# A change to a kernel

A Trainium2 kernel in raw Bass. Each change is traced through the code before it is run; then its result is given, and at the end why.

## The inputs

From the reference program:

~~~python
kernel_name = 'mk_adaln_ffn_d1_seqx_r4_1817b6'
~~~

The reference program's inputs, by name, type and shape:

~~~text
x: float32 [8, 256, 1024]
itok_B_0_7: int32 [8]
L0_cond_W: float32 [1024, 1024]
L0_cond_Wr: float32 [8, 1024]
L0_cond_A: float32 [8, 16, 1024]
L0_cond_B: float32 [8, 1024, 16]
L0_ffn_weight: float32 [1024, 1024]
L0_ffn_bias: float32 [1024]
L0_ffn_centroids: float32 [64, 1024]
L0_ffn_assignments: int32 [1024]
~~~

## The kernel

This version passes the check below. Parts that the changes do not touch are left out, as marked.

~~~python
from contextlib import ExitStack
import concourse.bass as bass
from concourse import mybir
ALU = mybir.AluOpType
ACT = mybir.ActivationFunctionType
AX_X = mybir.AxisListType.X
F32 = mybir.dt.float32
F32R = mybir.dt.float32r
BF16 = mybir.dt.bfloat16
I32 = mybir.dt.int32
U32 = mybir.dt.uint32
P = 128
HALF = 512
LANG_BIAS = 5.0
SCALING = 2.0
THRESHOLD = 0.01
TEMPERATURE = 0.1
NB, S, D, O, FO = 8, 256, 1024, 1024, 1024
E, R, C = 8, 16, 64
ER = E * R
NT = NB * S // P
NPAIR = NT // 2
KD = D // P
KO = O // P
KG = KD + 1
KH = KD // 2
AW = ER + E
AWG = AW + C
A1 = (HALF - C) // 2
A2 = (HALF - A1) // 2
PIECES = 4
JP = KO // PIECES
NQ = 4
STEPS = [(0, 1), (1, 2), (2, 3), (3, 4), (4, 6), (6, 8)]
R11, R21, R22, T1, T2, T3, T4 = range(7)
S1, S2, S3, S4 = range(4)
ROUTER_STEPS = 11
SOFT_STEPS = 7
WARM_UP = 19
BANK_G = [3, 2]
BANK_AW = [0, 4]
BANK_HGT = 6
BANK_X, BANK_Y, BANK_V, BANK_W = range(4)
def adaln_ffn_kernel(nc, x, xt, ids, w9, wq, awt, v1, v2, bias, assign, out):
    x_t = x.rearrange("b s d -> (b s) d")
    out_t = out.rearrange("b s d -> (b s) d")
    with ExitStack() as ctx:
        def sb(name, shape, dt, stack=ctx):
            return stack.enter_context(nc.sbuf_tensor(name, shape, dt))
        def sb_split(name, shape, stack=ctx):
            with nc.sbuf_tensor(name + "_raw", shape, F32) as raw:
                pass
            return raw, sb(name + "_lo", shape, F32R, stack)
        def sem(name):
            return ctx.enter_context(nc.semaphore(name))
        ident = sb("ident", [P, P], F32)
        gb_hi = sb("gb_hi", [P, C], F32R)
        gb_lo = sb("gb_lo", [P, C], F32R)
        onehot_a = sb("onehot_a", [C, FO], BF16)
        iota8 = sb("iota8", [P, E], F32)
        pidx = sb("pidx", [P, 1], F32)
        lang_bias = sb("lang_bias", [P, NB, E], F32)
        ones_b = sb("ones_b", [P, P], BF16)
        hit_sum = sb("hit_sum", [P, 2, C], F32)
        hit_b = sb("hit_b", [P, 2, C], BF16)
        csel = sb("csel", [C, P], BF16)
        qsel = sb("qsel", [P, NT], F32)
        rl = sb("rl", [P, 2, E], F32)
        m8 = sb("m8", [P, 2, 8], F32)
        idx8 = sb("idx8", [P, 2, 8], U32)
        diff = sb("diff", [P, 2], F32)
        e2 = sb("e2", [P, 2], F32)
        den = sb("den", [P, 2], F32)
        wts = sb("wts", [P, 2, 2], F32)
        pick = sb("pick", [P, 2, 2, E], F32)
        gates = sb("gates", [P, 2, E], F32)
        hg = sb("hg", [P, 2, ER], F32)
        mx = sb("mx", [P, 2], F32)
        negb = sb("negb", [P, 2], F32)
        ex = sb("ex", [P, 2, C], F32)
        esum = sb("esum", [P, 2], F32)
        rsum = sb("rsum", [P, 2], F32)
        hits = sb("hits", [P, 2, C], F32)
        ids_raw = sb("ids_raw", [P, NB], I32)
        hgt_hi = sb("hgt_hi", [P, 2 * P], F32R)
        hgt_lo = sb("hgt_lo", [P, 2 * P], F32R)
        with ExitStack() as early:
            as_raw = sb("as_raw", [C, FO], I32, early)
            as_neg = sb("as_neg", [C, FO], F32, early)
        hgt_all = sb("hgt_all", [P, NT * P], F32)
        gop_raw, gop_lo = sb_split("gop", [P, 7, KH, HALF])
        gop_hi_r = sb("gop_hi_r", [P, 3, KH, HALF], F32R)
        with ExitStack() as first_sweep:
            vt1_raw, vt1_lo = sb_split("vt1", [P, KO, HALF], first_sweep)
            vt1_hi = sb("vt1_hi", [P, KO, HALF], F32R, first_sweep)
        gop_hi_t = sb("gop_hi_t", [P, 4, KH, HALF], F32R)
        gb3_raw, gb3_lo = sb_split("gb3", [P, 3, HALF])
        with ExitStack() as early:
            awt_raw = sb("awt_raw", [P, KD, AW], F32, early)
        gb3_hi = sb("gb3_hi", [P, 3, HALF], F32R)
        with ExitStack() as first_blocks:
            wq_raw, wq_lo = sb_split("wq", [P, KO, NQ * P], first_blocks)
            pad0 = sb("pad0", [P, KO * (4 * A2 - NQ * P)], F32, first_blocks)
            wq_hi = sb("wq_hi", [P, KO, NQ * P], F32R, first_blocks)
        with ExitStack() as sweeps:
            vt2_raw, vt2_lo = sb_split("vt2", [P, KO, 4 * A2], sweeps)
            vt2_hi = sb("vt2_hi", [P, KO, 4 * A2], F32R, sweeps)
            aw_hi = sb("aw_hi", [P, KD, AWG], F32R, sweeps)
            aw_lo = sb("aw_lo", [P, KD, AWG], F32R, sweeps)
            w_hi, w_lo, w_in_place = [], [], []
            for b in range(2):
                w_hi.append(sb(f"w{b}_hi", [P, KO, P], F32R, sweeps))
                raw, lo = sb_split(f"w{b}", [P, KO, P], sweeps)
                w_in_place.append(raw)
                w_lo.append(lo)
            xt_raw, xt_lo, wraw = [], [], []
            for b in range(2):
                raw, lo = sb_split(f"xt{b}", [P, KD, P], sweeps)
                xt_raw.append(raw)
                xt_lo.append(lo)
            with ExitStack() as early:
                wraw = [sb(f"wraw{b}", [P, KO, P], F32, early) for b in range(2)]
            xt_hi = [sb(f"xt{b}_hi", [P, KD, P], F32R, sweeps) for b in range(2)]
        sl_s_hi = sb("sl_s_hi", [P, 4, KH, P], F32R)
        sl_s_lo = sb("sl_s_lo", [P, 4, KH, P], F32R)
        u = sb("u", [P, 4, HALF], F32)
        nat = [[sb(f"nat{s}{c}", [P, D], F32) for c in range(2)] if s == 0 else
               [sb(f"nat{s}0", [P, D], F32)] for s in range(2)]
        bias_row = sb("bias_row", [P, FO], F32)
        mask_row = sb("mask_row", [P, FO], BF16)
        hgm_hi = [sb(f"hgm{b}_hi", [P, 2 * P], F32R) for b in range(2)]
        hgm_lo = [sb(f"hgm{b}_lo", [P, 2 * P], F32R) for b in range(2)]
        pad1 = sb("pad1", [P, 2 * KD * AWG - 1024 - 512 - 1024], F32)
        sl_a_hi = sb("sl_a_hi", [P, KD, P], F32R)
        sl_a_lo = sb("sl_a_lo", [P, KD, P], F32R)
        sl_22_hi = sb("sl_22_hi", [P, KH, P], F32R)
        sl_22_lo = sb("sl_22_lo", [P, KH, P], F32R)
        nat[1].append(sb("nat11", [P, D], F32))
        pad2 = sb("pad2", [P, 2, KD, P], F32)
        s_raw = sb("s_raw", [P, 4, KH, P], F32)
        ps = ctx.enter_context(nc.psum_tensor("ps", [P, 8, HALF], F32))
        def ps_aw(n):
            at = BANK_AW[n % 2]
            return ps[:, at:at + 2, :]
        ps_hgt = ps[:, BANK_HGT, 0:2 * P]
        wq_landed = [sem(f"wq_landed{p}") for p in range(len(STEPS))]
        wq_hi_done = sem("wq_hi_done")
        wq_split = sem("wq_split")
        v1_landed = [sem(f"v1_landed{p}") for p in range(len(STEPS))]
        v2_landed = [sem(f"v2_landed{p}") for p in range(PIECES)]
        v1_hi = sem("v1_hi")
        v1_split = sem("v1_split")
        v2_hi = sem("v2_hi")
        v2_split = sem("v2_split")
        awt_landed = sem("awt_landed")
        awt_hi = sem("awt_hi")
        awt_split = sem("awt_split")
        ids_landed = sem("ids_landed")
        assign_landed = sem("assign_landed")
        bias_landed = sem("bias_landed")
        w_landed = [sem(f"w_landed{b}") for b in range(2)]
        w_hi_done = sem("w_hi_done")
        w_split = sem("w_split")
        xt_landed = [sem(f"xt_landed{c}") for c in range(2)]
        xt_hi_done = [sem(f"xt_hi_done{c}") for c in range(2)]
        xt_split = [sem(f"xt_split{c}") for c in range(2)]
        nat_landed = [[sem(f"nat_landed{s}{c}") for c in range(2)] for s in range(2)]
        out_stored = [[sem(f"out_stored{s}{c}") for c in range(2)] for s in range(2)]
        const_ready = sem("const_ready")
        setup_step = sem("setup_step")
        g_ready = sem("g_ready")
        g_evicted = sem("g_evicted")
        cent_split = sem("cent_split")
        t_step = sem("t_step")
        t_made = sem("t_made")
        r_hi = sem("r_hi")
        t_hi = sem("t_hi")
        gop_split = sem("gop_split")
        gbd_made = sem("gbd_made")
        gb3_hi_done = sem("gb3_hi_done")
        gb3_split = sem("gb3_split")
        aw_ready = [sem(f"aw_ready{c}") for c in range(2)]
        router = sem("router")
        e2_ready = sem("e2_ready")
        gates_ready = sem("gates_ready")
        hg_ready = sem("hg_ready")
        hgt_ready = sem("hgt_ready")
        hgt_stored = sem("hgt_stored")
        hgt_hi_done = sem("hgt_hi_done")
        hgt_split = sem("hgt_split")
        logits_ready = sem("logits_ready")
        soft = sem("soft")
        exp_done = sem("exp_done")
        hit_ready = sem("hit_ready")
        count_ready = sem("count_ready")
        csel_ready = sem("csel_ready")
        mask_ready = sem("mask_ready")
        mask_done = sem("mask_done")
        bias_masked = sem("bias_masked")
        l1_used = sem("l1_used")
        l22_used = sem("l22_used")
        s_step = sem("s_step")
        s_made = sem("s_made")
        sa_hi = sem("sa_hi")
        sa_split = sem("sa_split")
        s22_hi = sem("s22_hi")
        s22_split = sem("s22_split")
        ss_hi = sem("ss_hi")
        ss_split = sem("ss_split")
        hgm_hi_done = sem("hgm_hi_done")
        hgm_split = sem("hgm_split")
        x_bank = sem("x_bank")
        y_bank = sem("y_bank")
        v_bank = sem("v_bank")
        w_bank = sem("w_bank")
        p1_kept = sem("p1_kept")
        u2_kept = sem("u2_kept")
        u3_kept = sem("u3_kept")
        p5_kept = sem("p5_kept")
        sum11 = sem("sum11")
        sum12 = sem("sum12")
        sum21 = sem("sum21")
        sum22 = sem("sum22")
        based = [sem(f"based{c}") for c in range(2)]
        masked = [sem(f"masked{c}") for c in range(2)]
        result = [sem(f"result{c}") for c in range(2)]
        block = ctx.enter_context(nc.Block())
        W9 = list(range(KG)) + list(range(1, KG)) + [0]
        def w_count(q):
            return q - NQ + 1
        def bank_of(m):
            return NQ + m if m < NQ else BANK_G[(m + 1) % 2]
        def blocks_before(q):
            return q + 1 if q < KG else KG + 2 * (q - KG) + 2
        def chunk_number(n, c):
            return KG + 2 * n + c + 1
        @block.sync
        def _(sp):
            def flat(tile):
                return tile.rearrange("p k t -> p (k t)")
            def load_w(q):
                b = q % 2
                if q <= KG:
                    if q >= NQ + 2:
                        sp.wait_ge(w_split, w_count(q - 2))
                    sp.dma_start(flat(wraw[b][:]), w9[W9[q]]).then_inc(w_landed[b], 16)
                else:
                    sp.wait_ge(g_ready, blocks_before(q - 2))
                    sp.dma_start(flat(w_in_place[b][:]), w9[W9[q]]).then_inc(w_landed[b], 16)
            def load_xt(c, tile):
                sp.dma_start(flat(xt_raw[c][:]), xt[tile]).then_inc(xt_landed[c], 16)
            def load_first(p):
                j0, j1 = STEPS[p]
                at = slice(j0 * HALF, j1 * HALF)
                sp.dma_start(flat(vt1_raw[:, j0:j1, :]), v1[:, at]).then_inc(v1_landed[p], 16)
                sp.dma_start(flat(wq_raw[:, j0:j1, :]), wq[:, at]).then_inc(wq_landed[p], 16)
            def load_v2(p):
                sp.dma_start(flat(vt2_raw[:, JP * p:JP * p + JP, :]), v2[p]).then_inc(v2_landed[p], 16)
            def load_nat(i, c):
                s = i % 2
                if i >= 2:
                    sp.wait_ge(out_stored[s][c], 16 * (i // 2))
                sp.dma_start(nat[s][c][:], x_t[(2 * i + c) * P:(2 * i + c + 1) * P, :]).then_inc(nat_landed[s][c], 16)
            def store(i, c):
                s = i % 2
                sp.wait_ge(result[c], i + 1)
                sp.dma_start(out_t[(2 * i + c) * P:(2 * i + c + 1) * P, :], nat[s][c][:]).then_inc(out_stored[s][c], 16)
            for p in range(len(STEPS)):
                load_first(p)
            load_w(4)
            load_w(5)
            sp.dma_start(flat(awt_raw[:]), awt).then_inc(awt_landed, 16)
            sp.dma_start(ids_raw[:], ids.partition_broadcast(P)).then_inc(ids_landed, 16)
            sp.dma_start(as_raw[:], assign.partition_broadcast(C)).then_inc(assign_landed, 16)
            load_w(6)
            load_w(7)
            sp.wait_ge(g_ready, NQ)
            for p in range(PIECES):
                load_v2(p)
            load_w(8)
            load_w(9)
            load_xt(0, 0)
            load_xt(1, 1)
            load_w(10)
            for n in range(1, NPAIR):
                sp.wait_ge(aw_ready[0], n)
                load_xt(0, 2 * n)
                load_w(n + KG + 1)
                sp.wait_ge(aw_ready[1], n)
                load_xt(1, 2 * n + 1)
            sp.wait_ge(aw_ready[0], NPAIR)
            load_xt(0, 0)
            sp.wait_ge(aw_ready[1], NPAIR)
            load_xt(1, 1)
            sp.dma_start(bias_row[:], bias.partition_broadcast(P)).then_inc(bias_landed, 16)
            sp.wait_ge(g_ready, blocks_before(2 * KG - 1))
            for i in range(2):
                for c in range(2):
                    load_nat(i, c)
            for i in range(NPAIR):
                if i + 1 < NPAIR:
                    sp.wait_ge(s_made, i + 1)
                    sp.wait_ge(sa_split, i + 1)
                    load_xt(0, 2 * i + 2)
                    sp.wait_ge(s22_split, i + 1)
                    load_xt(1, 2 * i + 3)
                if i >= 1:
                    store(i - 1, 0)
                    store(i - 1, 1)
                    if i + 1 < NPAIR:
                        load_nat(i + 1, 0)
                        load_nat(i + 1, 1)
            i = NPAIR - 1
            store(i, 1)
            sp.wait_ge(result[0], i + 1)
            at = slice(2 * i * P, (2 * i + 1) * P)
            sp.dma_start(out_t[at, 0:HALF], nat[i % 2][0][:, 0:HALF]).then_inc(out_stored[i % 2][0], 16)
            sp.wait_ge(result[0], i + 2)
            sp.dma_start(out_t[at, HALF:FO], nat[i % 2][0][:, HALF:FO]).then_inc(out_stored[i % 2][0], 16)
            for s in range(2):
                for c in range(2):
                    sp.wait_ge(out_stored[s][c], 16 * (NPAIR // 2 + (s == i % 2 and c == 0)))
        @block.gpsimd
        def _(pool):
            nc.gpsimd.memset(ident[:], 0.0).then_inc(const_ready, 1)
            pool.wait_ge(const_ready, 1)
            nc.gpsimd.affine_select(out=ident[:], in_=ident[:], compare_op=ALU.not_equal, fill=1.0, base=0,
                                    pattern=[[-1, P]], channel_multiplier=1).then_inc(const_ready, 1)
            nc.gpsimd.iota(iota8[:], [[1, E]], base=0, channel_multiplier=0,
                           allow_small_or_imprecise_dtypes=True).then_inc(const_ready, 1)
            nc.gpsimd.iota(pidx[:], [[0, 1]], base=0, channel_multiplier=1,
                           allow_small_or_imprecise_dtypes=True).then_inc(const_ready, 1)
            nc.gpsimd.memset(ones_b[:], 1.0).then_inc(const_ready, 1)
        def raw_of(kb, cols):
            at = slice(R11, T3 + 1, T3) if kb % 2 == 0 else slice(R21, R22 + 1)
            return gop_raw[:, at, kb // 2, cols]
        def chunk_cols(c):
            return slice(A1 + c * A2, A1 + (c + 1) * A2)
        @block.scalar
        def _(act):
            def copy(dst, src):
                return nc.scalar.activation(dst, src, ACT.Copy)
            def split_w(q):
                b = q % 2
                if q >= NQ + 2:
                    act.wait_ge(g_ready, blocks_before(q - 2))
                act.wait_ge(w_landed[b], 16 * ((q - NQ) // 2 + 1))
                copy(w_hi[b][:], (wraw if q <= KG else w_in_place)[b][:]).then_inc(w_hi_done, 1)
            def split_first(p):
                j = slice(*STEPS[p])
                act.wait_ge(v1_landed[p], 16)
                copy(vt1_hi[:, j, :], vt1_raw[:, j, :]).then_inc(v1_hi, 1)
                act.wait_ge(wq_landed[p], 16)
                copy(wq_hi[:, j, :], wq_raw[:, j, :]).then_inc(wq_hi_done, 1)
            def split_v2(p):
                act.wait_ge(v2_landed[p], 16)
                j = slice(JP * p, JP * p + JP)
                copy(vt2_hi[:, j, :], vt2_raw[:, j, :]).then_inc(v2_hi, 1)
            def r_part(jj, cols, number):
                act.wait_ge(g_evicted, number)
                copy(gop_hi_r[:, :, jj, cols], gop_raw[:, 0:3, jj, cols]).then_inc(r_hi, 1)
            def t_part(jj):
                act.wait_ge(t_made, KH + jj + 1)
                copy(gop_hi_t[:, :, jj, :], gop_raw[:, T1:T4 + 1, jj, :]).then_inc(t_hi, 1)
            for p in range(len(STEPS)):
                split_first(p)
            split_w(4)
            split_w(5)
            def split_x(c, n):
                act.wait_ge(xt_landed[c], 16 * (n + 1))
                if n == 0:
                    act.wait_ge(w_split, w_count(KD + c))
                else:
                    act.wait_ge(aw_ready[c], n)
                copy(xt_hi[c][:], xt_raw[c][:]).then_inc(xt_hi_done[c], 1)
            for m in range(KG):
                if m == KD:
                    split_x(0, 0)
                    split_x(1, 0)
                elif m >= NQ:
                    split_w(m + 2)
                act.wait_ge(g_ready, m + 1)
                src = ps[:, bank_of(m), :]
                halves = src[:, 0:2 * A1].rearrange("p (h f) -> p h f", h=2)
                copy(gb3_raw[:, 0:2, 0:A1] if m == 0 else raw_of(m - 1, slice(0, A1)), halves)
                copy(gb_hi[:] if m == 0 else aw_hi[:, m - 1, AW:AWG], src[:, 2 * A1:HALF]).then_inc(g_evicted, 1)
                if NQ <= m < NQ + PIECES:
                    split_v2(m - NQ)
                if m == 3:
                    act.wait_ge(awt_landed, 16)
                    copy(aw_hi[:, :, 0:AW], awt_raw[:]).then_inc(awt_hi, 1)
                if m == KD:
                    split_w(m + 2)
                if m >= 2 and m % 2 == 0:
                    r_part(m // 2 - 1, slice(0, A1), m + 1)
            def evict(n, c):
                act.wait_ge(g_ready, chunk_number(n, c))
                halves = ps[:, BANK_G[c], 0:2 * A2].rearrange("p (h f) -> p h f", h=2)
                copy(raw_of(n, chunk_cols(c)) if n < KD else gb3_raw[:, 0:2, chunk_cols(c)],
                     halves).then_inc(g_evicted, 1)
            def router_exp(n):
                act.wait_ge(router, ROUTER_STEPS * n + 4)
                nc.scalar.activation(e2[:], diff[:], ACT.Exp).then_inc(e2_ready, 1)
            def keep_hgt(n):
                act.wait_ge(hgt_ready, n + 1)
                if n == 0:
                    act.wait_ge(setup_step, 7)
                copy(hgt_all[:, 2 * n * P:(2 * n + 2) * P], ps_hgt).then_inc(hgt_stored, 1)
                if n >= 1:
                    act.wait_ge(logits_ready, n)
                copy(hgt_hi[:], ps_hgt).then_inc(hgt_hi_done, 1)
            def softmax_exp(n):
                act.wait_ge(soft, SOFT_STEPS * n + 2)
                if n >= 1:
                    act.wait_ge(soft, SOFT_STEPS * (n - 1) + 5)
                for c in range(2):
                    nc.scalar.activation(ex[:, c, :], ps_aw(n)[:, c, AW:AWG], ACT.Exp, bias=negb[:, c:c + 1],
                                         scale=1.0 / TEMPERATURE, accum_out=esum[:, c:c + 1]).then_inc(exp_done, 1)
            for n in range(NPAIR):
                if n >= 1:
                    split_x(0, n)
                    if n >= 2 and n % 2 == 0:
                        r_part(n // 2 - 1, slice(A1, HALF), chunk_number(n - 1, 1))
                    elif n >= 2:
                        t_part(n // 2 - 1)
# ... lines 426 to 434 left out
            def keep(dst, bank, i, free, kept):
                if i >= 1:
                    act.wait_ge(free, i)
                copy(u[:, dst, :], ps[:, 4 * (i % 2) + bank, :]).then_inc(kept, 1)
            def hi_a(i):
                act.wait_ge(xt_landed[0], 16 * (NPAIR + i + 1))
                if i == 0:
                    act.wait_ge(g_ready, blocks_before(2 * KG - 2))
                else:
                    act.wait_ge(l1_used, i)
                copy(sl_a_hi[:], xt_raw[0][:]).then_inc(sa_hi, 1)
            def hi_22(i):
                act.wait_ge(xt_landed[1], 16 * (NPAIR + i + 1))
                if i == 0:
                    act.wait_ge(g_ready, blocks_before(2 * KG - 1))
                else:
                    act.wait_ge(l22_used, i)
                copy(sl_22_hi[:], xt_raw[1][:, 1::2, :]).then_inc(s22_hi, 1)
            def hi_s(i):
                act.wait_ge(s_made, i + 1)
                if i == 0:
                    act.wait_ge(g_ready, blocks_before(2 * KG - 1))
                else:
                    act.wait_ge(w_bank, 2 * i)
                copy(sl_s_hi[:], s_raw[:]).then_inc(ss_hi, 1)
            def hi_hgm(i):
                if i == 0:
                    act.wait_ge(aw_ready[1], NPAIR)
                if i >= 2:
                    act.wait_ge(w_bank, 2 * (i - 1))
                copy(hgm_hi[i % 2][:], hgt_all[:, 2 * i * P:(2 * i + 2) * P]).then_inc(hgm_hi_done, 1)
            hi_a(0)
            r_part(KH - 1, slice(A1, HALF), chunk_number(KD - 1, 1))
            t_part(KH - 1)
            router_exp(NPAIR - 1)
            evict(KD, 0)
            hi_hgm(0)
            evict(KD, 1)
            keep_hgt(NPAIR - 1)
            hi_22(0)
            for i in range(NPAIR):
                hi_s(i)
                act.wait_ge(x_bank, 3 * i + 1)
                keep(0, BANK_X, i, result[0], p1_kept)
                if i == 0:
                    act.wait_ge(gbd_made, 1)
                    copy(gb3_hi[:], gb3_raw[:]).then_inc(gb3_hi_done, 1)
                    hi_a(1)
                    softmax_exp(NPAIR - 1)
                elif i + 1 < NPAIR:
                    hi_a(i + 1)
                    hi_22(i + 1)
                    hi_hgm(i + 1)
                act.wait_ge(x_bank, 3 * i + 2)
                keep(1, BANK_X, i, result[0], u2_kept)
                act.wait_ge(w_bank, 2 * i + 1)
                keep(3, BANK_W, i, result[1], p5_kept)
                if i == 0:
                    hi_22(1)
                    hi_hgm(1)
                act.wait_ge(x_bank, 3 * i + 3)
                keep(2, BANK_X, i, result[1], u3_kept)
                if i == 0:
                    act.wait_ge(mask_ready, 1)
                    copy(mask_row[:].rearrange("p (c f) -> p c f", c=2), ps[:, 6:8, :]).then_inc(mask_done, 1)
        @block.vector
        def _(dve):
            def rest(dst, src, hi):
                return nc.vector.tensor_tensor(dst, src, hi.bitcast(F32), ALU.subtract)
            def minus(dst, a, b):
                return nc.vector.tensor_tensor(dst, a, b, ALU.subtract)
            def split_w(q):
                b = q % 2
                dve.wait_ge(w_hi_done, w_count(q))
                rest(w_lo[b][:], (wraw if q <= KG else w_in_place)[b][:], w_hi[b][:]).then_inc(w_split, 1)
            def split_first(p):
                j = slice(*STEPS[p])
                dve.wait_ge(v1_hi, p + 1)
                rest(vt1_lo[:, j, :], vt1_raw[:, j, :], vt1_hi[:, j, :]).then_inc(v1_split, 1)
                dve.wait_ge(wq_hi_done, p + 1)
                rest(wq_lo[:, j, :], wq_raw[:, j, :], wq_hi[:, j, :]).then_inc(wq_split, 1)
            def split_v2(p):
                dve.wait_ge(v2_hi, p + 1)
                j = slice(JP * p, JP * p + JP)
                rest(vt2_lo[:, j, :], vt2_raw[:, j, :], vt2_hi[:, j, :]).then_inc(v2_split, 1)
            def t_sums(k, jj, cols, number):
                g = gop_raw[:, :, jj, cols]
                dve.wait_ge(g_evicted, number)
                minus(g[:, T1, :], g[:, T3, :], g[:, R11, :]).then_inc(t_step, 1)
                dve.wait_ge(t_step, 3 * k + 1)
                minus(g[:, T3, :], g[:, R22, :], g[:, T3, :]).then_inc(t_step, 1)
                minus(g[:, T2, :], g[:, R22, :], g[:, T1, :]).then_inc(t_step, 1)
                dve.wait_ge(t_step, 3 * k + 3)
                minus(g[:, T4, :], g[:, T2, :], g[:, R21, :]).then_inc(t_made, 1)
            def r_rest(k, jj, cols):
                dve.wait_ge(t_made, k + 1)
                dve.wait_ge(r_hi, k + 1)
                rest(gop_lo[:, 0:3, jj, cols], gop_raw[:, 0:3, jj, cols], gop_hi_r[:, :, jj, cols]).then_inc(gop_split, 1)
            def t_rest(jj):
                dve.wait_ge(t_hi, jj + 1)
                rest(gop_lo[:, T1:T4 + 1, jj, :], gop_raw[:, T1:T4 + 1, jj, :], gop_hi_t[:, :, jj, :]).then_inc(gop_split, 1)
            for p in range(len(STEPS)):
                split_first(p)
            split_w(4)
            split_w(5)
            def split_x(c, n):
                dve.wait_ge(xt_hi_done[c], n + 1)
                rest(xt_lo[c][:], xt_raw[c][:], xt_hi[c][:]).then_inc(xt_split[c], 1)
            def set_up():
                dve.wait_ge(const_ready, 5)
                dve.wait_ge(ids_landed, 16)
                dve.wait_ge(assign_landed, 16)
                nc.vector.memset(hit_sum[:], 0.0).then_inc(setup_step, 1)
                nc.vector.tensor_tensor(lang_bias[:], ids_raw[:].unsqueeze(2).broadcast_to([P, NB, E]),
                                        iota8[:].unsqueeze(1).broadcast_to([P, NB, E]),
                                        ALU.is_equal).then_inc(setup_step, 1)
                nc.vector.tensor_scalar(as_neg[:], as_raw[:], 0.0, float(C), ALU.is_lt, ALU.mult).then_inc(setup_step, 1)
                dve.wait_ge(setup_step, 3)
                nc.vector.tensor_scalar(lang_bias[:], lang_bias[:], LANG_BIAS, None, ALU.mult).then_inc(setup_step, 1)
                nc.vector.tensor_tensor(as_neg[:], as_raw[:], as_neg[:], ALU.add).then_inc(setup_step, 1)
                dve.wait_ge(setup_step, 5)
                nc.vector.tensor_scalar(as_neg[:], as_neg[:], 0.0, float(C - 1), ALU.max, ALU.min).then_inc(setup_step, 1)
                dve.wait_ge(setup_step, 6)
                nc.vector.tensor_scalar(onehot_a[:], as_neg[:], pidx[0:C, :], None, ALU.is_equal).then_inc(setup_step, 1)
            for m in range(KG):
                if m == KD:
                    split_x(0, 0)
                    split_x(1, 0)
                elif m >= NQ:
                    split_w(m + 2)
                dve.wait_ge(g_evicted, m + 1)
                cent = ps[:, bank_of(m), 2 * A1:HALF]
                if m == 0:
                    rest(gb_lo[:], cent, gb_hi[:]).then_inc(cent_split, 1)
                else:
                    rest(aw_lo[:, m - 1, AW:AWG], cent, aw_hi[:, m - 1, AW:AWG]).then_inc(cent_split, 1)
                if NQ <= m < NQ + PIECES:
                    split_v2(m - NQ)
# ... lines 573 to 618 left out
            def split_hgt(n):
                dve.wait_ge(hgt_hi_done, n + 1)
                rest(hgt_lo[:], hgt_all[:, 2 * n * P:(2 * n + 2) * P], hgt_hi[:]).then_inc(hgt_split, 1)
            def softmax_max(n):
                base = SOFT_STEPS * n
                dve.wait_ge(logits_ready, n + 1)
                nc.vector.tensor_reduce(mx[:], ps_aw(n)[:, :, AW:AWG], AX_X, ALU.max).then_inc(soft, 1)
                dve.wait_ge(soft, base + 1)
                nc.vector.tensor_scalar(negb[:], mx[:], -1.0 / TEMPERATURE, None, ALU.mult).then_inc(soft, 1)
            def softmax_hits(n):
                base = SOFT_STEPS * n
                dve.wait_ge(exp_done, 2 * n + 2)
                nc.vector.reciprocal(rsum[:], esum[:]).then_inc(soft, 1)
                dve.wait_ge(soft, base + 3)
                for c in range(2):
                    nc.vector.tensor_scalar(hits[:, c, :], ex[:, c, :], rsum[:, c:c + 1], THRESHOLD,
                                            ALU.mult, ALU.is_gt).then_inc(soft, 1)
                dve.wait_ge(soft, base + 5)
                nc.vector.tensor_reduce(qsel[:, 2 * n:2 * n + 2], hits[:], AX_X, ALU.max).then_inc(soft, 1)
                nc.vector.tensor_tensor(hit_sum[:], hit_sum[:], hits[:], ALU.add).then_inc(soft, 1)
            for n in range(1, NPAIR):
# ... lines 640 to 642 left out
                if n >= 2 and n % 2 == 0:
                    t_sums(KH + jj, jj, slice(A1, HALF), chunk_number(n - 1, 1))
                    r_rest(KH + jj, jj, slice(A1, HALF))
                elif n >= 2:
                    t_rest(jj)
# ... lines 648 to 652 left out
            def s_sums(i):
                for c in range(2):
                    dve.wait_ge(xt_landed[c], 16 * (NPAIR + i + 1))
                if i >= 1:
                    dve.wait_ge(ss_split, i)
                else:
                    for c in range(2):
                        dve.wait_ge(aw_ready[c], NPAIR)
# ... lines 661 to 668 left out
            def rest_a(i):
                dve.wait_ge(sa_hi, i + 1)
                rest(sl_a_lo[:], xt_raw[0][:], sl_a_hi[:]).then_inc(sa_split, 1)
            def rest_22(i):
                dve.wait_ge(s22_hi, i + 1)
                rest(sl_22_lo[:], xt_raw[1][:, 1::2, :], sl_22_hi[:]).then_inc(s22_split, 1)
            def rest_s(i):
                dve.wait_ge(ss_hi, i + 1)
                rest(sl_s_lo[:], s_raw[:], sl_s_hi[:]).then_inc(ss_split, 1)
            def rest_hgm(i):
                dve.wait_ge(hgm_hi_done, i + 1)
                rest(hgm_lo[i % 2][:], hgt_all[:, 2 * i * P:(2 * i + 2) * P], hgm_hi[i % 2][:]).then_inc(hgm_split, 1)
            t_sums(2 * KH - 1, KH - 1, slice(A1, HALF), chunk_number(KD - 1, 1))
            r_rest(2 * KH - 1, KH - 1, slice(A1, HALF))
            rest_a(0)
            route(NPAIR - 1)
# ... lines 685 to 694 left out
            def bank(i, b):
                return ps[:, 4 * (i % 2) + b, :]
            def add11(i):
                dve.wait_ge(y_bank, i + 1)
                dve.wait_ge(p1_kept, i + 1)
                nc.vector.tensor_tensor(u[:, 0, :], bank(i, BANK_Y), u[:, 0, :], ALU.add).then_inc(sum11, 1)
            def add12(i):
                dve.wait_ge(w_bank, 2 * i + 2)
                dve.wait_ge(u2_kept, i + 1)
                nc.vector.tensor_tensor(u[:, 1, :], bank(i, BANK_W), u[:, 1, :], ALU.add).then_inc(sum12, 1)
            def add22(i):
                dve.wait_ge(p5_kept, i + 1)
                dve.wait_ge(u3_kept, i + 1)
                nc.vector.tensor_tensor(u[:, 3, :], bank(i, BANK_X), u[:, 3, :], ALU.add).then_inc(sum22, 1)
            def add21(i):
                dve.wait_ge(v_bank, i + 1)
                dve.wait_ge(u3_kept, i + 1)
                minus(u[:, 2, :], u[:, 2, :], bank(i, BANK_V)).then_inc(sum21, 1)
            def base(i, c, cols=slice(0, FO)):
                at = nat[i % 2][c][:, cols]
                dve.wait_ge(nat_landed[i % 2][c], 16 * (i // 2 + 1))
                nc.vector.scalar_tensor_tensor(out=at, in0=bias_row[:, cols], scalar=qsel[:, 2 * i + c:2 * i + c + 1],
                                               in1=at, op0=ALU.mult, op1=ALU.add).then_inc(based[c], 1)
            def mask(i, c):
                w = u[:, 2 * c:2 * c + 2, :].rearrange("p h f -> p (h f)")
                first, second = (sum11, sum12) if c == 0 else (sum21, sum22)
                dve.wait_ge(first, i + 1)
                dve.wait_ge(second, i + 1)
                nc.vector.scalar_tensor_tensor(out=w, in0=w, scalar=qsel[:, 2 * i + c:2 * i + c + 1], in1=mask_row[:],
                                               op0=ALU.mult, op1=ALU.mult).then_inc(masked[c], 1)
            def finish(i, c):
                w = u[:, 2 * c:2 * c + 2, :].rearrange("p h f -> p (h f)")
                at = nat[i % 2][c][:]
                dve.wait_ge(masked[c], i + 1)
                dve.wait_ge(based[c], i + 1)
                nc.vector.tensor_tensor(at, w, at, ALU.add).then_inc(result[c], 1)
            softmax_max(NPAIR - 1)
            s_sums(1)
# ... lines 733 to 748 left out
            for i in range(1, NPAIR):
                if i == 1:
                    base(0, 0)
                    mask(0, 0)
                    finish(0, 0)
                    rest_s(1)
                    base(0, 1)
                    mask(0, 1)
                    finish(0, 1)
                else:
                    add22(i - 1)
                    add21(i - 1)
                    base(i - 1, 1)
                    mask(i - 1, 1)
                    add12(i - 1)
                    base(i - 1, 0)
                    mask(i - 1, 0)
                    finish(i - 1, 1)
                    finish(i - 1, 0)
                    rest_s(i)
                if i + 1 < NPAIR:
                    s_sums(i + 1)
                add11(i)
                if i + 1 < NPAIR:
                    rest_a(i + 1)
                    rest_22(i + 1)
                    rest_hgm(i + 1)
            i = NPAIR - 1
            f1, f2 = slice(0, HALF), slice(HALF, FO)
            at = nat[i % 2][0]
            def mask_last(h, cols, done):
                dve.wait_ge(done, i + 1)
                nc.vector.scalar_tensor_tensor(out=u[:, h, :], in0=u[:, h, :], scalar=qsel[:, 2 * i:2 * i + 1],
                                               in1=mask_row[:, cols], op0=ALU.mult, op1=ALU.mult).then_inc(masked[0], 1)
            def finish_last(h, cols):
                dve.wait_ge(masked[0], i + 1 + h)
                dve.wait_ge(based[0], i + 1)
                nc.vector.tensor_tensor(at[:, cols], u[:, h, :], at[:, cols], ALU.add).then_inc(result[0], 1)
            base(i, 0)
            mask_last(0, f1, sum11)
            base(i, 1)
            finish_last(0, f1)
            add22(i)
            add21(i)
            mask(i, 1)
            finish(i, 1)
            add12(i)
            mask_last(1, f2, sum12)
            finish_last(1, f2)
        @block.tensor
        def _(pe):
            def three(dst, l_hi, l_lo, r_hi, r_lo, start, stop):
                nc.tensor.matmul(dst, l_hi, r_hi, start=start, stop=False, skip_group_check=True)
                nc.tensor.matmul(dst, l_hi, r_lo, start=False, stop=False, skip_group_check=True)
                return nc.tensor.matmul(dst, l_lo, r_hi, start=False, stop=stop, skip_group_check=True)
            pe.wait_ge(const_ready, 2)
            for _ in range(WARM_UP):
                nc.tensor.transpose(ps[:, 0, 0:P], ident[:], ident[:])
            def first(m, left, j, right, start=False, stop=False):
                return nc.tensor.matmul(ps[:, bank_of(m), :], left[:, j, m * P:(m + 1) * P], right[:, j, :],
                                        start=start, stop=stop, skip_group_check=True)
            pe.wait_ge(v1_hi, 1)
            pe.wait_ge(wq_hi_done, 1)
            for m in range(NQ):
                first(m, wq_hi, 0, vt1_hi, start=True)
            pe.wait_ge(v1_split, 1)
            for m in range(NQ):
                first(m, wq_hi, 0, vt1_lo)
            pe.wait_ge(wq_split, 1)
            for m in range(NQ):
                first(m, wq_lo, 0, vt1_hi)
            for p in range(1, len(STEPS)):
                pe.wait_ge(v1_split, p + 1)
                pe.wait_ge(wq_split, p + 1)
                for m in range(NQ):
                    for j in range(*STEPS[p]):
                        first(m, wq_hi, j, vt1_hi)
                        first(m, wq_hi, j, vt1_lo)
                        last = first(m, wq_lo, j, vt1_hi, stop=j == KO - 1)
                    if p == len(STEPS) - 1:
                        last.then_inc(g_ready, 1)
            for m in range(NQ, KG):
                b = m % 2
                if m >= NQ + 2:
                    pe.wait_ge(cent_split, m - 1)
                pe.wait_ge(w_split, w_count(m))
                for j in range(KO):
                    last = three(ps[:, bank_of(m), :], w_hi[b][:, j, :], w_lo[b][:, j, :], vt1_hi[:, j, :], vt1_lo[:, j, :],
                                 j == 0, j == KO - 1)
                last.then_inc(g_ready, 1)
            def chunk(n, c):
                q = KG + n
                b = q % 2
                if c == 0:
                    pe.wait_ge(w_split, w_count(q))
                if n == 0:
                    pe.wait_ge(cent_split, KD + c)
                    pe.wait_ge(v2_split, PIECES)
                else:
                    pe.wait_ge(g_evicted, chunk_number(n - 1, c))
                cols = slice(2 * A2 * c, 2 * A2 * (c + 1))
                for j in range(KO):
                    last = three(ps[:, BANK_G[c], 0:2 * A2], w_hi[b][:, j, :], w_lo[b][:, j, :], vt2_hi[:, j, cols],
                                 vt2_lo[:, j, cols], j == 0, j == KO - 1)
                last.then_inc(g_ready, 1)
            def token_product(c, n):
                pe.wait_ge(xt_split[c], n + 1)
                if n == 0:
                    pe.wait_ge(awt_split, 1)
                    pe.wait_ge(cent_split, KG)
                if n >= 2:
                    pe.wait_ge(exp_done, 2 * n - 2)
                for k in range(KD):
                    last = three(ps_aw(n)[:, c, 0:AWG], xt_hi[c][:, k, :], xt_lo[c][:, k, :], aw_hi[:, k, :],
                                 aw_lo[:, k, :], k == 0, k == KD - 1)
                last.then_inc(aw_ready[c], 1)
            def turn_hg(n):
                pe.wait_ge(hg_ready, n + 1)
                if n >= 1:
                    pe.wait_ge(hgt_hi_done, n)
                for c in range(2):
                    last = nc.tensor.transpose(ps_hgt[:, c * P:(c + 1) * P], hg[:, c, :], ident[:])
                last.then_inc(hgt_ready, 1)
            def lora_logits(n):
                pe.wait_ge(hgt_split, n + 1)
                for c in range(2):
                    t = slice(c * P, (c + 1) * P)
                    last = three(ps_aw(n)[:, c, AW:AWG], hgt_hi[:, t], hgt_lo[:, t], gb_hi[:], gb_lo[:], False, True)
                last.then_inc(logits_ready, 1)
# ... lines 878 to 889 left out
            def right(op):
                return (gop_hi_r, op) if op <= R22 else (gop_hi_t, op - T1)
            def product(i, bank, left, op, start, stop=True):
                hi, at = right(op)
                dst = ps[:, 4 * (i % 2) + bank, :]
                for k in range(KH):
                    l_hi, l_lo = left(k)
                    last = three(dst, l_hi, l_lo, hi[:, at, k, :], gop_lo[:, op, k, :], start and k == 0,
                                 stop and k == KH - 1)
                return last
            def lora(i, bank, c, half):
                t = slice(c * P, (c + 1) * P)
                return three(ps[:, 4 * (i % 2) + bank, :], hgm_hi[i % 2][:, t], hgm_lo[i % 2][:, t],
                             gb3_hi[:, half, :], gb3_lo[:, half, :], False, True)
            def l11(k):
                return sl_a_hi[:, 2 * k, :], sl_a_lo[:, 2 * k, :]
            def l12(k):
                return sl_a_hi[:, 2 * k + 1, :], sl_a_lo[:, 2 * k + 1, :]
            def l22(k):
                return sl_22_hi[:, k, :], sl_22_lo[:, k, :]
            def s_of(s):
                return lambda k: (sl_s_hi[:, s, k, :], sl_s_lo[:, s, k, :])
            def hit_counts():
                pe.wait_ge(hit_ready, 1)
                for c in range(2):
                    last = nc.tensor.matmul(ps[0:C, 7, 0:P], hit_b[:, c, :], ones_b[:], start=(c == 0), stop=(c == 1))
                last.then_inc(count_ready, 1)
            def column_mask():
                pe.wait_ge(csel_ready, 1)
                for c in range(2):
                    last = nc.tensor.matmul(ps[:, 6 + c, :], csel[:], onehot_a[:, c * HALF:(c + 1) * HALF],
                                            start=True, stop=True)
                last.then_inc(mask_ready, 1)
            def lora11(i):
                pe.wait_ge(hgm_split, i + 1)
                lora(i, BANK_Y, 0, 0).then_inc(y_bank, 1)
            def lora21(i):
                lora(i, BANK_V, 1, 2).then_inc(v_bank, 1)
# ... lines 928 to 973 left out
_INS = ["x", "xt", "itok_B_0_7", "w9", "wq", "awt", "v1", "v2", "L0_ffn_bias", "L0_ffn_assignments"]
def laid_out(x, A, Wr, W, B, V, cent):
# ... lines 976 to 980 left out
    def turned(v):
        v = v.reshape(v.shape[0], PIECES, JP, P).transpose(1, 3, 2, 0)
        return v.reshape(PIECES, P, -1)
    def both(lo, hi):
        return [V[lo:hi], V[HALF + lo:HALF + hi]]
    v1 = turned(np.concatenate(both(0, A1) + [cent], 0)).transpose(1, 0, 2).reshape(P, KO * HALF)
    v2 = turned(np.concatenate(both(A1, A1 + A2) + both(A1 + A2, HALF), 0))
    w9 = np.concatenate([b, w], 0)
    wq = w9[0:NQ].reshape(NQ, P, KO, P).transpose(1, 2, 0, 3).reshape(P, KO * NQ * P)
    return {"xt": xt, "w9": w9, "wq": wq, "awt": awt, "v1": v1, "v2": v2}
def kernel(**inputs):
    import numpy as np
# ... lines 993 to 999 left out
    for name in _INS:
        a = np.ascontiguousarray(given[name])
        arrays[f"in_{name}"] = a
        args.append(nc.dram_tensor(f"in_{name}", a.shape, mybir.dt.from_np(a.dtype), kind="ExternalInput").ap())
    shape = given["x"].shape
    out = nc.dram_tensor("out_0", shape, F32, kind="ExternalOutput").ap()
# ... lines 1006 to 1009 left out
~~~

## The check

Each version is built for the chip and then run in the instruction-level simulator with its race detector on. The run must end, and the outputs must be finite and agree with the reference within bounds. A version can fail by a data race, a semaphore race, a deadlock, NaN or inf, wrong values, a read of memory that it has not written, or a refusal by the build. The simulator fills memory that was never written with NaN and refuses most reads of bytes that still belong to an earlier tile.

## Change 1, to the kernel above

~~~diff
--- before.py
+++ after.py
@@ -31,6 +31,7 @@
 PIECES = 4
 JP = KO // PIECES
 NQ = 4
+ACT_LOADS = 2
 STEPS = [(0, 1), (1, 2), (2, 3), (3, 4), (4, 6), (6, 8)]
 R11, R21, R22, T1, T2, T3, T4 = range(7)
 S1, S2, S3, S4 = range(4)
@@ -253,7 +254,8 @@
                 j0, j1 = STEPS[p]
                 at = slice(j0 * HALF, j1 * HALF)
                 sp.dma_start(flat(vt1_raw[:, j0:j1, :]), v1[:, at]).then_inc(v1_landed[p], 16)
-                sp.dma_start(flat(wq_raw[:, j0:j1, :]), wq[:, at]).then_inc(wq_landed[p], 16)
+                if p >= ACT_LOADS:
+                    sp.dma_start(flat(wq_raw[:, j0:j1, :]), wq[:, at]).then_inc(wq_landed[p], 16)
             def load_v2(p):
                 sp.dma_start(flat(vt2_raw[:, JP * p:JP * p + JP, :]), v2[p]).then_inc(v2_landed[p], 16)
             def load_nat(i, c):
@@ -350,8 +352,9 @@
                 j = slice(*STEPS[p])
                 act.wait_ge(v1_landed[p], 16)
                 copy(vt1_hi[:, j, :], vt1_raw[:, j, :]).then_inc(v1_hi, 1)
-                act.wait_ge(wq_landed[p], 16)
-                copy(wq_hi[:, j, :], wq_raw[:, j, :]).then_inc(wq_hi_done, 1)
+                if p >= 1:
+                    act.wait_ge(wq_landed[p], 16)
+                    copy(wq_hi[:, j, :], wq_raw[:, j, :]).then_inc(wq_hi_done, 1)
             def split_v2(p):
                 act.wait_ge(v2_landed[p], 16)
                 j = slice(JP * p, JP * p + JP)
@@ -362,6 +365,10 @@
             def t_part(jj):
                 act.wait_ge(t_made, KH + jj + 1)
                 copy(gop_hi_t[:, :, jj, :], gop_raw[:, T1:T4 + 1, jj, :]).then_inc(t_hi, 1)
+            for p in range(ACT_LOADS):
+                j0, j1 = STEPS[p]
+                nc.scalar.dma_start(wq_raw[:, j0:j1, :].rearrange("p j t -> p (j t)"),
+                                    wq[:, j0 * HALF:j1 * HALF]).then_inc(wq_landed[p], 16)
             for p in range(len(STEPS)):
                 split_first(p)
             split_w(4)
@@ -509,6 +516,9 @@
                 rest(w_lo[b][:], (wraw if q <= KG else w_in_place)[b][:], w_hi[b][:]).then_inc(w_split, 1)
             def split_first(p):
                 j = slice(*STEPS[p])
+                if p == 0:
+                    dve.wait_ge(wq_landed[0], 16)
+                    nc.vector.tensor_copy(wq_hi[:, j, :], wq_raw[:, j, :]).then_inc(wq_hi_done, 1)
                 dve.wait_ge(v1_hi, p + 1)
                 rest(vt1_lo[:, j, :], vt1_raw[:, j, :], vt1_hi[:, j, :]).then_inc(v1_split, 1)
                 dve.wait_ge(wq_hi_done, p + 1)
~~~

### Trace

1. Hunks in order.
 - `ACT_LOADS = 2` is a new constant.
 - `load_first` on SP issues the `wq_raw` load only for p >= 2. It touches `wq_raw` and `wq_landed[0]`, `wq_landed[1]`.
 - Scalar `split_first` skips the `wq_hi` copy, its wait on `wq_landed[0]` and its increment of `wq_hi_done` for p = 0.
 - Scalar stream: two DMAs of `wq_raw` pieces 0 and 1 are placed first, incrementing `wq_landed[0]` and `wq_landed[1]` by 16.
 - Vector `split_first`, p = 0: it waits for `wq_landed[0]`, does a `tensor_copy` of `wq_raw` into `wq_hi` at j = 0, and increments `wq_hi_done` by 1.

2. Are the moved loads complete? STEPS[0] = (0, 1) gives DRAM columns 0:512 and STEPS[1] = (1, 2) gives 512:1024. SP now does p = 2..5, covering j = 2..8. The SBUF side is [128, 1, 512] flattened to [128, 512], with NQ * P = 512, and the DRAM side is [128, 512] of fp32. Each `wq_landed[p]` still receives exactly one increment of 16. A plain fp32 copy without a cast, issued from ACT, is HWDGE and legal. All 8 pieces are loaded once, so nothing in `wq_raw` stays unwritten.

3. Do the ACT loads conflict with other users of those bytes? `wq_raw` shares its bytes with `wq_lo`, through `sb_split`, and later with the second-sweep tiles that take the freed space. The first write over piece 0 is `rest(wq_lo...)` on Vector. It comes after `dve.wait_ge(wq_landed[0], 16)` and, for piece 1, after ACT's copy, which waited on `wq_landed[1]`. SP's `load_v2` waits for `g_ready` >= 4, which PE increments only after all six `wq_split` steps. The chain covers both DMAs.

4. Is the DMA at the head of the ACT stream able to block anything? It has no wait in front of it. ACT then enters `split_first(0)`, waiting on `v1_landed[0]` from SP. No cycle appears here.

5. Is the new operand pair legal on Vector? The source is fp32 [128, 1, 512] in SBUF and the destination is F32R in SBUF with the same shape. A copy or cast is a Vector operation, and both tiles start at partition 0. The old copy also wrote an F32R tile, from ACT. Whether both engines round to F32R bit for bit alike is not stated in the Trainium skill, but `wq_lo` is computed as raw minus the actual `wq_hi`, so a rounding difference would be absorbed in the remainder. No value fault is visible.

6. Who increments `wq_hi_done` now? Before the change, ACT did all six in program order, so count p + 1 meant pieces 0..p. Now Vector does one (piece 0) and ACT does five (pieces 1..5). The total is still 6, so the last wait, `dve.wait_ge(wq_hi_done, 6)`, can be met. The question is whether count 1 still means piece 0.

7. ACT's path to its first increment: `act.wait_ge(v1_landed[0], 16)`, copy `vt1_hi` piece 0, increment `v1_hi`; then `act.wait_ge(v1_landed[1], 16)`, copy `vt1_hi` piece 1; then `act.wait_ge(wq_landed[1], 16)`, copy `wq_hi` j = 1, increment `wq_hi_done`. None of these waits is on anything Vector produces. `wq_landed[1]` belongs to a different DMA from `wq_landed[0]`, and completion is not FIFO per issuing engine according to the Trainium skill's DMA page. Vector's path is `dve.wait_ge(wq_landed[0], 16)` and then the copy. The two increments are therefore concurrent: either may be first.

8. Who waits with a value that either can meet? PE has `pe.wait_ge(v1_hi, 1)` and `pe.wait_ge(wq_hi_done, 1)`, and then `first(m, wq_hi, 0, vt1_hi, start=True)` for m = 0..3, which reads `wq_hi[:, 0, :]`. If ACT's piece 1 increment arrives first, the value is 1 and PE proceeds while Vector's copy of j = 0 may be unfinished. `v1_hi` >= 1 is an ACT event for `vt1_hi` and says nothing about Vector. PE waits on `v1_split` and `wq_split` only after this first group of four matmuls. Nothing printed closes this.

9. Vector's own wait for p = 0: after the copy it does `dve.wait_ge(v1_hi, 1)`, `rest(vt1_lo...)`, then `dve.wait_ge(wq_hi_done, 1)` and `rest(wq_lo...)`, which reads `wq_hi` j = 0. This wait too can be met by ACT's increment. The intervening `rest(vt1_lo)` makes a stale read less likely physically, but the wait is still ambiguous, and the earlier semaphore contract is gone.

10. For p = 1: `dve.wait_ge(wq_hi_done, 2)`. Two increments come from {Vector piece 0, ACT piece 1, ACT piece 2}. ACT piece 2 could arrive before Vector's own copy only if that copy were still unfinished, yet Vector has passed `wq_hi_done` >= 1, which itself proves only one of them. With the last piece, value 6 needs all increments, so the ambiguity disappears at the end. In PE's later loops, the waits are `v1_split` and `wq_split`, both incremented by Vector alone, so those counts keep their meaning.

11. How likely is the bad order in simulated time? Vector's copy needs only the first ACT DMA. ACT's increment needs two `vt1` copies, the second DMA and a `wq` copy. In the usual timing Vector comes first, and the numbers come out right. So wrong values are unlikely; the fault would be reported by the race analysis, which looks at ordering rather than the timing of one run.

12. Is a deadlock possible instead? Vector waits on `wq_landed[0]` (ACT's first instruction), then `v1_hi` >= 1 (ACT's first copy), then its own increment. ACT's later waits on Vector, such as `w_split` in `split_x`, come well after `split_first`. No cycle exists.

13. Weighing. Loads, operand shapes and aliasing close. The finding is `wq_hi_done`, incremented by two engines that nothing orders, with `pe.wait_ge(wq_hi_done, 1)` satisfiable by ACT's piece 1 increment as well as Vector's piece 0 increment. This ambiguity exists on every schedule and sits at the first matmul. The consequent data race on `wq_hi[:, 0, :]` between Vector's write and PE's read has the same root. The defect lies in a wait that different increments can meet, so a semaphore race is the expected first report, with the data race as the nearest alternative. The lines left out come later in the streams and do not bear on it.

Verdict before the run: it fails with a semaphore race (chance of passing: 7 in 100).

### Result

The version failed with a semaphore race.

~~~text
SemaphoreRace: Activation (I-252) increments semaphore 106:wq_hi_done from 1 to 2 and is not ordered after DVE (I-723)'s wait for it >= 1, which can be met by DVE (I-719) (incremented it to 1) and also by this update: on hardware the wait may pass after either.
~~~

## Trying a fix

Step 9 found this wait: DVE I-723 waits for `wq_hi_done` (106) >= 1, meant for DVE I-719's piece 0 copy; Activation I-252 is ACT's piece 1 increment. Step 8's PE wait shares the slip. Vector's piece needs its own semaphore; ACT's remaining counts then become p.

~~~diff
--- before.py
+++ after.py
@@ -147,4 +147,5 @@
         wq_landed = [sem(f"wq_landed{p}") for p in range(len(STEPS))]
         wq_hi_done = sem("wq_hi_done")
+        wq0_hi_done = sem("wq0_hi_done")
         wq_split = sem("wq_split")
         v1_landed = [sem(f"v1_landed{p}") for p in range(len(STEPS))]
@@ -519,8 +520,11 @@
                 if p == 0:
                     dve.wait_ge(wq_landed[0], 16)
-                    nc.vector.tensor_copy(wq_hi[:, j, :], wq_raw[:, j, :]).then_inc(wq_hi_done, 1)
+                    nc.vector.tensor_copy(wq_hi[:, j, :], wq_raw[:, j, :]).then_inc(wq0_hi_done, 1)
                 dve.wait_ge(v1_hi, p + 1)
                 rest(vt1_lo[:, j, :], vt1_raw[:, j, :], vt1_hi[:, j, :]).then_inc(v1_split, 1)
-                dve.wait_ge(wq_hi_done, p + 1)
+                if p == 0:
+                    dve.wait_ge(wq0_hi_done, 1)
+                else:
+                    dve.wait_ge(wq_hi_done, p)
                 rest(wq_lo[:, j, :], wq_raw[:, j, :], wq_hi[:, j, :]).then_inc(wq_split, 1)
             def split_v2(p):
@@ -819,5 +823,5 @@
                                         start=start, stop=stop, skip_group_check=True)
             pe.wait_ge(v1_hi, 1)
-            pe.wait_ge(wq_hi_done, 1)
+            pe.wait_ge(wq0_hi_done, 1)
             for m in range(NQ):
                 first(m, wq_hi, 0, vt1_hi, start=True)
~~~

`wq0_hi_done` gets only Vector's one increment, and both piece 0 readers wait for it. `wq_hi_done` gets only ACT's five, so count p covers pieces 1..p and its last wait, for 5, can be met. One semaphore more should fit. The remaining risks are a left-out use of the old count, which is unlikely, and a fault in the new DMAs or in Vector's F32R copy that the first report hid. Chance of passing: 93 in 100.

The patched version passed the check.

The run confirms that one semaphore per incrementing engine satisfies the check; the patched version was not run on a chip. The patch cures the fault: Vector keeps the piece 0 copy, ACT keeps its loads, and no engine waits for more than it needs. It gives up one more semaphore and nothing of the change. The waits that could be met by the wrong increment, Vector's and PE's, are mended; the run did not test the two edits apart.

## Why change 1 failed

For a wait for at least a count, an increment that the wait did not count is safe when it is ordered after that wait, or after the increments that the wait counted. The checker's message states the first half. Before the change one engine raised `wq_hi_done` in program order, so ACT's later increments followed the one counted.

A chip could be harmed (not run). In the failing version `pe.wait_ge(wq_hi_done, 1)` can pass on ACT's piece 1 while `wq_hi[:, 0, :]` is unwritten. For the Vector pair alone harm is less likely, since `rest(vt1_lo...)` stands between.

The trace in hindsight. The forecast before the first run was right. Steps 6 to 8 decided it, and step 9 names the wait that the message reports. Step 13 puts PE's wait first; the message names a Vector wait with the same root.

Step 2 is false in "covering j = 2..8": STEPS from p = 2 covers j = 2 to 7. It is also false in "All 8 pieces are loaded once": there are six pieces holding eight j columns. Neither touches the finding.

The result settles that the checker objects to the ambiguous wait even when Vector's increment came first, the order that step 11 expected. Step 5 left Vector's rounding to F32R open; the patched version keeps that copy, and its outputs agree with the reference within bounds.

To carry over. When one piece of a counted series moves to another engine, check every wait on that semaphore, including the mover's own. Short of its full total, a count that two unordered engines raise may no longer say which piece is done.
